# A change to a kernel

A Trainium2 kernel in raw Bass. Each change is traced through the code before it is run; then its result is given, and at the end why.

## The inputs

From the reference program:

~~~python
kernel_name = 'mk_adaln_ffn_d2_seqx_r4_24f8ba'
~~~

The reference program's inputs, by name, type and shape:

~~~text
x: float32 [64, 64, 1024]
itok_B_0_15: int32 [64]
itok_B_3_7: int32 [64]
L0_cond_weights: float32 [16, 64, 64]
L0_ffn_W_base: float32 [1024, 1024]
L0_ffn_b_base: float32 [1024]
L0_ffn_W_gate: float32 [8, 1024]
L0_ffn_A: float32 [8, 16, 1024]
L0_ffn_B: float32 [8, 1024, 16]
L1_cond_weight: float32 [8, 1024, 1024]
L1_ffn_A: float32 [8, 16, 1024]
L1_ffn_B: float32 [8, 1024, 16]
L1_ffn_Wr: float32 [8, 1024]
L1_ffn_br: float32 [8]
~~~

## The kernel

This version passes the check below. Parts that the changes do not touch are left out, as marked.

~~~python
from contextlib import ExitStack
import concourse.bass as bass
from concourse import mybir
F32 = mybir.dt.float32
F32R = mybir.dt.float32r
I32 = mybir.dt.int32
U32 = mybir.dt.uint32
ALU = mybir.AluOpType
ACT = mybir.ActivationFunctionType
AX = mybir.AxisListType
P = 128
SAMPLES = 64
CH = 64
D = 1024
KC = D // P
TILES = SAMPLES * CH // P
CONDS = 16
EXPERTS = 8
RANK = 16
HR = EXPERTS * RANK
HG = HR + EXPERTS
NW = HG + D
GROUPS = [(0, 386), (386, 774), (774, NW)]
# ... lines 24 to 31 stand in the diff
            return ctx.enter_context(nc.sbuf_tensor(name, shape, dt))
        def ps(name):
            return ctx.enter_context(nc.psum_tensor(name, [P, 512], F32))
        def sem(name):
            return ctx.enter_context(nc.semaphore(name))
        w0_hi = sb("w0_hi", [P, KC * NW], F32R)
        w0_lo = sb("w0_lo", [P, KC * NW], F32R)
        b0_hi = sb("b0_hi", [P, D], F32R)
        b0_lo = sb("b0_lo", [P, D], F32R)
        b1_hi = sb("b1_hi", [P, D], F32R)
        b1_lo = sb("b1_lo", [P, D], F32R)
        folded = sb("folded", [P, EXPERTS, KC, HG], F32)
        cond_table = sb("cond_table", [P, CONDS, CH], F32)
        bias_rows = sb("bias_rows", [P, D], F32)
        br_rows = sb("br_rows", [P, EXPERTS], F32)
        ids = sb("ids", [1, 2 * SAMPLES], I32)
        identity = sb("identity", [P, P], F32)
        expert_no = sb("expert_no", [P, EXPERTS], F32)
        ring = sb("ring", [P, RING, D], F32)
        yT = sb("yT", [P, 2, 2, D], F32R)
        adapter = sb("adapter", [P, KC, 2, 2, HG], F32R)
        ag1_cut = adapter[:, :, 0, :, :]
        x_hi = sb("x_hi", [P, D], F32R)
        x_lo = sb("x_lo", [P, D], F32R)
        zero_cols = sb("zero_cols", [P, 1], F32)
        wait_col = sb("wait_col", [P, 1], F32)
# ... lines 58 to 63 stand in the diff
        top_at = sb("top_at", [P, 8], U32)
        top_no = sb("top_no", [P, 2], F32)
        neg_max0 = sb("neg_max0", [P, 1], F32)
        top_exp = sb("top_exp", [P, 2], F32)
        top_sum = sb("top_sum", [P, 1], F32)
        top_inv = sb("top_inv", [P, 1], F32)
        top_w = sb("top_w", [P, 2], F32)
        route_a = sb("route_a", [P, EXPERTS], F32)
        route_b = sb("route_b", [P, EXPERTS], F32)
        route = sb("route", [P, EXPERTS], F32)
# ... lines 74 to 76 left out
        low_hi = sb("low_hi", [P, HG], F32)
        low_lo = sb("low_lo", [P, HG], F32)
        lg = sb("lg", [P, HG], F32)
        logits1 = sb("logits1", [P, EXPERTS], F32)
        max1 = sb("max1", [P, 1], F32)
        neg_max1 = sb("neg_max1", [P, 1], F32)
        exp1 = sb("exp1", [P, EXPERTS], F32)
        sum1 = sb("sum1", [P, 1], F32)
        inv1 = sb("inv1", [P, 1], F32)
        score = sb("score", [P, EXPERTS], F32)
        lw = sb("lw", [P, HR], F32)
        lwT_hi = sb("lwT_hi", [P, P], F32R)
        lwT_lo = sb("lwT_lo", [P, P], F32R)
        main_ps = [ps(f"main_ps{g}") for g in range(3)]
        turn_ps = [ps(f"turn_ps{b}") for b in range(2)]
# ... lines 92 to 109 stand in the diff
        x_hi_done = sem("x_hi_done")
        x_lo_done = sem("x_lo_done")
        wc_hi_done = sem("wc_hi_done")
        wc_lo_done = sem("wc_lo_done")
        xb_done = sem("xb_done")
        yT_done = sem("yT_done")
        y_summed = sem("y_summed")
        yT_hi_done = sem("yT_hi_done")
        yT_lo_done = sem("yT_lo_done")
        hg_done = sem("hg_done")
# ... lines 120 to 126 left out
        x1_done = sem("x1_done")
# ... lines 128 to 130 left out
        adapter_hi_done = sem("adapter_hi_done")
        adapter_lo_done = sem("adapter_lo_done")
        low_done = sem("low_done")
        halves_summed = sem("halves_summed")
        lg_done = sem("lg_done")
        score_step = sem("score_step")
        exp1_done = sem("exp1_done")
        lwT_done = sem("lwT_done")
        lwT_hi_done = sem("lwT_hi_done")
# ... lines 140 to 151 stand in the diff
        w0_hi3 = w0_hi[:, :].rearrange("p (k n) -> p k n", k=KC)
        w0_lo3 = w0_lo[:, :].rearrange("p (k n) -> p k n", k=KC)
        def turned(b):
            return turn_ps[b][:, :].rearrange("p (k s t) -> p k s t", k=KC // 2, s=2)
        def x1T_part(b, part):
            return x1T[:, b * KC // 2:(b + 1) * KC // 2, :, part, :]
# ... lines 158 to 182 stand in the diff
                             ).then_inc(x_landed[s], 16)
            def store_out(q, r):
                s = r % RING
                sp.wait_ge(final_done, 8 * q + 2 * r + 2)
# ... lines 187 to 193 stand in the diff
                if not last:
                    sp.wait_ge(stored[(r - 2) % RING], 16 * q + 16 * ((r - 2) // RING + 1))
                    load_x(q, r + 2)
            with sp.Fori(0, (TILES - 4) // 4) as q:
                for r in range(2, 6):
                    iteration(q, r)
            for r in range(TILES - 2, TILES + 2):
                iteration(0, r, last=True)
            for s in range(RING):
                sp.wait_ge(stored[s], 16 * TILES // RING)
        @block.tensor
        def _(pe):
            def product(dst, st_hi, st_lo, mv_hi, mv_lo, start, stop):
# ... lines 207 to 229 stand in the diff
                if batch == 0:
                    pe.wait_ge(x_lo_done, 4 * q + r + 1)
                    pe.wait_ge(wc_lo_done, 8 * q + 2 * r + 2)
                    if r >= 3 or later:
                        pe.wait_ge(lg_done, 8 * q + 2 * (r - 3) + 2)
                for c in range(batch * KC // 2, (batch + 1) * KC // 2):
                    if batch == 1 and c % 2 == 0:
                        pe.wait_ge(y_summed, 16 * q + 4 * r + c // 2 - 1)
                    bank = turn_ps[c // 2 % 2]
                    at = c % 2 * 2 * P
                    pe.matmul(bank[:, at:at + 2 * P], x_hi[:, c * P:(c + 1) * P],
                              wc[:, :, :].rearrange("p h n -> p (h n)"),
                              start=True, stop=False, skip_group_check=True)
                    mm = pe.matmul(bank[:, at:at + P], x_lo[:, c * P:(c + 1) * P], wc[:, 0, :],
                                   start=False, stop=True, skip_group_check=True)
                    if c % 2 == 1:
                        mm.then_inc(yT_done, 1)
            def make_out(q, r):
                pe.wait_ge(lwT_lo_done, 4 * q + r + 1)
                for b in range(2):
# ... lines 250 to 259 stand in the diff
                return mm
            def delta(g):
                a, b = GROUPS[g]
                a0 = max(a, HG)
                return product(main_ps[g][:, a0 - a:b - a], hwT_hi[:, :], hwT_lo[:, :],
                               b0_hi[:, a0 - HG:b - HG], b0_lo[:, a0 - HG:b - HG], False, True)
            def turn_x1(q, r):
                pe.wait_ge(x1_done, 12 * q + 3 * r + 3)
                for c in range(KC):
                    mm = pe.transpose(turn_ps[c // 4][:, (c % 4) * P:(c % 4 + 1) * P],
                                      ring[:, r % RING, c * P:(c + 1) * P], identity[:, :])
                    if c % 4 == 3:
                        mm.then_inc(x1T_done, 1)
            def make_low(q, r):
                pe.wait_ge(adapter_lo_done, 8 * q + 2 * r + 2)
                pe.wait_ge(x1T_lo_done, 8 * q + 2 * r + 2)
                for b, bank in enumerate((low_ps, turn_ps[0])):
                    for k in range(KC):
                        mm = pe.matmul(bank[:, 0:2 * HG], x1T[:, k, b, :, :].rearrange("p h n -> p (h n)"),
                                       adapter[:, k, b, :, :].rearrange("p h n -> p (h n)"),
# ... lines 280 to 305 stand in the diff
                    make_low(q, r - 1)
                if l0:
                    pe.wait_ge(route_step, ROUTE_STEPS * (4 * q + r + 1))
                    if r >= 2 or not isinstance(q, int):
                        pe.wait_ge(final_done, 8 * q + 2 * (r - 2) + 1)
# ... lines 311 to 317 stand in the diff
                if l0:
                    pe.wait_ge(hwT_lo_done, 4 * q + r + 1)
                    for g in range(3):
                        delta(g).then_inc(main_done, 1)
            make_yT(0, 0, 0)
            make_yT(0, 0, 1)
            pe.wait_ge(y_summed, 4)
            iteration(0, 0, l1=False, l1_out=False)
            iteration(0, 1, l1_out=False)
            with pe.Fori(0, (TILES - 4) // 4) as q:
                for r in range(2, 6):
                    iteration(q, r)
            iteration(0, TILES - 2)
            iteration(0, TILES - 1, ahead=False)
            iteration(0, TILES, l0=False, ahead=False)
            make_out(0, TILES - 1)
        @block.scalar
# ... lines 335 to 366 stand in the diff
                    act.wait_ge(yT_done, 16 * q + 4 * r)
                act.copy(x_hi[:, :], ring[:, r % RING, :]).then_inc(x_hi_done, 1)
            def cond_high(q, r):
                if r >= 1 or not isinstance(q, int):
                    act.wait_ge(yT_done, 16 * q + 4 * r)
                for b in range(2):
                    c = act.value_load(ids[0:1, bass.ds(8 * q + 2 * r + b, 1)], min_val=0, max_val=CONDS - 1)
                    half = slice(b * CH, (b + 1) * CH)
                    act.copy(wc[half, 0, half], cond_table[half, bass.ds(c, 1), :].rearrange("p a n -> p (a n)")
                             ).then_inc(wc_hi_done, 1)
            def yT_high(q, r):
                if r >= 2 or not isinstance(q, int):
                    act.wait_ge(main_done, 12 * q + 3 * (r - 2) + 3)
                for b in range(2):
                    act.wait_ge(y_summed, 16 * q + 4 * r + 2 * b + 2)
                    act.copy(yT[:, r % 2, 0, b * 512:(b + 1) * 512], y32[:, b * 512:(b + 1) * 512]).then_inc(yT_hi_done, 1)
            def adapter_high(q, r):
                if r >= 1 or not isinstance(q, int):
                    act.wait_ge(low_done, 8 * q + 2 * r)
                for b in range(2):
                    e = act.value_load(ids[0:1, bass.ds(SAMPLES + 8 * q + 2 * r + b, 1)],
                                       min_val=0, max_val=EXPERTS - 1)
                    act.copy(adapter[:, :, b, 0, :],
                             folded[:, bass.ds(e, 1), :, :].rearrange("p a k n -> p (a k) n")
                             ).then_inc(adapter_hi_done, 1)
            def x1T_high(q, r):
                if r >= 1 or not isinstance(q, int):
                    act.wait_ge(low_done, 8 * q + 2 * r)
                for b in range(2):
                    act.wait_ge(x1T_done, 8 * q + 2 * r + b + 1)
                    act.copy(x1T_part(b, 0), turned(b)).then_inc(x1T_hi_done, 1)
            def top_exps(q, r):
                act.wait_ge(route_step, ROUTE_STEPS * (4 * q + r) + 3)
                act.activation(top_exp[:, :], top8[:, 0:2], ACT.Exp, bias=neg_max0[:, 0:1],
                               accum_out=top_sum[:, :]).then_inc(top_exp_done, 1)
            def score_exps(q, r):
                act.wait_ge(score_step, SCORE_STEPS * (4 * q + r) + 3)
                act.activation(exp1[:, :], logits1[:, :], ACT.Exp, bias=neg_max1[:, 0:1],
                               accum_out=sum1[:, :]).then_inc(exp1_done, 1)
            def hwT_high(q, r):
                act.wait_ge(hwT_done, 4 * q + r + 1)
                if r >= 1 or not isinstance(q, int):
                    act.wait_ge(main_done, 12 * q + 3 * r)
                act.copy(hwT_hi[:, :], out_ps[0][:, 0:P]).then_inc(hwT_hi_done, 1)
            def lwT_high(q, r):
                act.wait_ge(lwT_done, 4 * q + r + 1)
                if r >= 1 or not isinstance(q, int):
                    act.wait_ge(out_done, 8 * q + 2 * r)
                act.copy(lwT_hi[:, :], low_ps[:, 0:P]).then_inc(lwT_hi_done, 1)
            def iteration(q, r, l0=True, l1=True, ahead=True, ahead2=True):
                if ahead:
                    yT_high(q, r + 1)
                if l1:
                    x1T_high(q, r - 1)
                if l0:
                    top_exps(q, r)
                if ahead2:
                    x_high(q, r + 2)
                    cond_high(q, r + 2)
                if l0:
                    hwT_high(q, r)
                if l1:
                    score_exps(q, r - 1)
                if l0:
                    adapter_high(q, r)
                if l1:
                    lwT_high(q, r - 1)
            act.wait_ge(const_set, 7)
            x_high(0, 0)
            cond_high(0, 0)
            yT_high(0, 0)
            x_high(0, 1)
            cond_high(0, 1)
            iteration(0, 0, l1=False)
            iteration(0, 1)
            with act.Fori(0, (TILES - 4) // 4) as q:
                for r in range(2, 6):
                    iteration(q, r)
            iteration(0, TILES - 2, ahead2=False)
            iteration(0, TILES - 1, ahead=False, ahead2=False)
            iteration(0, TILES, l0=False, ahead=False, ahead2=False)
        @block.vector
        def _(dve):
# ... lines 450 to 480 stand in the diff
                    dve.wait_ge(wc_hi_done, 8 * q + 2 * r + b + 1)
                    c = dve.value_load(ids[0:1, bass.ds(8 * q + 2 * r + b, 1)], min_val=0, max_val=CONDS - 1)
                    half = slice(b * CH, (b + 1) * CH)
                    dve.tensor_tensor(wc[half, 1, half],
                                      cond_table[half, bass.ds(c, 1), :].rearrange("p a n -> p (a n)"),
                                      wc[half, 0, half], ALU.subtract).then_inc(wc_lo_done, 1)
            def sum_y(q, r, batch):
                if r >= 1 or not isinstance(q, int):
                    dve.wait_ge(yT_lo_done, 8 * q + 2 * (r - 1) + batch + 1)
                for n in range(2):
                    pair = 2 * batch + n
                    bank = turn_ps[n][:, :].rearrange("p (c h n) -> p c n h", c=2, h=2)
                    dve.wait_ge(yT_done, 16 * q + 4 * r + pair + 1)
                    dve.reduce_sum(y32[:, pair * 2 * P:(pair + 1) * 2 * P].rearrange("p (c n) -> p c n", c=2),
                                   bank, AX.X).then_inc(y_summed, 1)
            def x1T_low(q, r):
                for b in range(2):
                    dve.wait_ge(x1T_hi_done, 8 * q + 2 * r + b + 1)
                    dve.tensor_tensor(x1T_part(b, 1), turned(b), x1T_part(b, 0), ALU.subtract
                                      ).then_inc(x1T_lo_done, 1)
            def final(q, r):
                for b in range(2):
                    row = ring[:, r % RING, b * 512:(b + 1) * 512]
                    dve.wait_ge(out_done, 8 * q + 2 * r + b + 1)
                    dve.tensor_tensor(row, row, out_ps[b][:, :], ALU.add).then_inc(final_done, 1)
            def copy_hg(q, r):
                dve.wait_ge(hg_done, 4 * q + r + 1)
                dve.tensor_copy(hg[:, :], main_ps[0][:, 0:HG]).then_inc(hg_copied, 1)
            def routing(q, r):
                def step(instruction, n):
                    instruction.then_inc(route_step, 1)
                def after(n):
                    dve.wait_ge(route_step, ROUTE_STEPS * (4 * q + r) + n)
                dve.wait_ge(hg_copied, 4 * q + r + 1)
                logits = hg[:, HR:HG]
                step(dve.reduce_max(max0[:, :], logits, AX.X), 1)
                step(dve.max(top8[:, :], logits), 2)
                after(2)
                step(dve.tensor_scalar(neg_max0[:, :], max0[:, :], -1.0, None, ALU.mult), 3)
                step(dve.max_index(top_at[:, :], top8[:, :], logits), 4)
                after(4)
                step(dve.tensor_copy(top_no[:, :], top_at[:, 0:2]), 5)
                dve.wait_ge(top_exp_done, 4 * q + r + 1)
                step(dve.reciprocal(top_inv[:, :], top_sum[:, :]), 6)
                after(6)
                step(dve.tensor_scalar(top_w[:, :], top_exp[:, :], top_inv[:, 0:1], None, ALU.mult), 7)
                after(7)
                step(dve.tensor_scalar(route_a[:, :], expert_no[:, :], top_no[:, 0:1], top_w[:, 0:1],
                                       ALU.is_equal, ALU.mult), 8)
                step(dve.tensor_scalar(route_b[:, :], expert_no[:, :], top_no[:, 1:2], top_w[:, 1:2],
                                       ALU.is_equal, ALU.mult), 9)
                after(9)
                step(dve.tensor_tensor(route[:, :], route_a[:, :], route_b[:, :], ALU.add), 10)
                after(10)
                if r >= 1 or not isinstance(q, int):
                    dve.wait_ge(hwT_done, 4 * q + r)
                step(dve.tensor_tensor(hw[:, :].rearrange("p (e k) -> p e k", k=RANK),
                                       hg[:, 0:HR].rearrange("p (e k) -> p e k", k=RANK),
                                       route[:, :].unsqueeze(2).to_broadcast([P, EXPERTS, RANK]),
                                       ALU.mult), 11)
            def sum_low(q, r, b):
                bank = (low_ps, turn_ps[0])[b]
                mine = slice(b * CH, (b + 1) * CH)
                dve.wait_ge(low_done, 8 * q + 2 * r + b + 1)
                for part, name in enumerate((low_hi, low_lo)):
                    rows = slice(part * CH, (part + 1) * CH)
                    dve.reduce_sum(name[mine, :], bank[rows, 0:2 * HG].rearrange("p (h n) -> p n h", h=2), AX.X
# ... lines 548 to 562 stand in the diff
                dve.tensor_scalar(score[:, :], exp1[:, :], inv1[:, 0:1], L1_SCALE,
                                  ALU.mult, ALU.mult).then_inc(score_step, 1)
                after(5)
                if r >= 1 or not isinstance(q, int):
                    dve.wait_ge(lwT_done, 4 * q + r)
                dve.tensor_tensor(lw[:, :].rearrange("p (e k) -> p e k", k=RANK),
                                  lg[:, 0:HR].rearrange("p (e k) -> p e k", k=RANK),
                                  score[:, :].unsqueeze(2).to_broadcast([P, EXPERTS, RANK]),
                                  ALU.mult).then_inc(score_step, 2)
            def hwT_low(q, r):
                dve.wait_ge(hwT_hi_done, 4 * q + r + 1)
                dve.tensor_tensor(hwT_lo[:, :], out_ps[0][:, 0:P], hwT_hi[:, :], ALU.subtract
                                  ).then_inc(hwT_lo_done, 1)
            def lwT_low(q, r):
                dve.wait_ge(lwT_hi_done, 4 * q + r + 1)
                dve.tensor_tensor(lwT_lo[:, :], low_ps[:, 0:P], lwT_hi[:, :], ALU.subtract
                                  ).then_inc(lwT_lo_done, 1)
            def add_base(q, r, g):
                a, b = GROUPS[g]
                a0 = max(a, HG)
# ... lines 583 to 596 stand in the diff
                    routing(q, r)
                if ahead2:
                    cond_low(q, r + 2)
# ... lines 600 to 605 stand in the diff
                    scoring(q, r - 1)
                    lwT_low(q, r - 1)
                if l0:
                    dve.wait_ge(xb_done, 4 * q + r + 1)
                    for g in range(3):
                        dve.wait_ge(main_done, 12 * q + 3 * r + g + 1)
                        add_base(q, r, g)
            cond_low(0, 0)
            sum_y(0, 0, 0)
            sum_y(0, 0, 1)
            cond_low(0, 1)
            iteration(0, 0, l1=False, l1_out=False)
            iteration(0, 1, l1_out=False)
            with dve.Fori(0, (TILES - 4) // 4) as q:
                for r in range(2, 6):
                    iteration(q, r)
            iteration(0, TILES - 2, ahead2=False)
            iteration(0, TILES - 1, ahead=False, ahead2=False)
            iteration(0, TILES, l0=False, ahead=False, ahead2=False)
            final(0, TILES - 1)
        @block.gpsimd
        def _(pool):
            pool.memset(identity[:, :], 0.0).then_inc(const_set, 1)
            pool.memset(wc[:, :, :].bitcast(F32), 0.0).then_inc(const_set, 2)
            pool.memset(zero_cols[:, :], 0.0).then_inc(const_set, 1)
# ... lines 631 to 654 stand in the diff
                pool.tensor_tensor(x_lo[:, :], row, x_hi[:, :], ALU.subtract).then_inc(x_lo_done, 1)
                pool.wait_ge(x_lo_done, 4 * q + r + 1)
                pool.tensor_tensor(row, row, bias_rows[:, :], ALU.add).then_inc(xb_done, 1)
            def adapter_low(q, r):
                if r >= 1 or not isinstance(q, int):
                    pool.wait_ge(adapter_lo_done, 8 * q + 2 * r)
                pool.wait_ge(adapter_hi_done, 8 * q + 2 * r + 2)
                pool.tensor_tensor(wait_col[:, :], zero_cols[:, :], zero_cols[:, :], ALU.add)
                for b in range(2):
                    e = pool.value_load(ids[0:1, bass.ds(SAMPLES + 8 * q + 2 * r + b, 1)],
                                        min_val=0, max_val=EXPERTS - 1)
                    pool.tensor_tensor(adapter[:, :, b, 1, :],
                                       folded[:, bass.ds(e, 1), :, :].rearrange("p a k n -> p (a k) n"),
                                       adapter[:, :, b, 0, :], ALU.subtract).then_inc(adapter_lo_done, 1)
            def yT_low(q, r):
                if r >= 2 or not isinstance(q, int):
                    pool.wait_ge(main_done, 12 * q + 3 * (r - 2) + 3)
                for b in range(2):
                    cols = slice(b * 512, (b + 1) * 512)
                    pool.wait_ge(yT_hi_done, 8 * q + 2 * r + b + 1)
                    pool.tensor_tensor(yT[:, r % 2, 1, cols], y32[:, cols], yT[:, r % 2, 0, cols], ALU.subtract
                                       ).then_inc(yT_lo_done, 1)
            def iteration(q, r, ahead=True, ahead2=True):
                if ahead:
# ... lines 679 to 687 left out
            with pool.Fori(0, (TILES - 4) // 4) as q:
# ... lines 689 to 691 left out
            iteration(0, TILES - 1, ahead=False, ahead2=False)
def kernel(**inputs):
# ... lines 694 to 698 left out
    def chunked(a, columns):
        return a.reshape(KC, P, columns).transpose(1, 0, 2).reshape(P, KC * columns)
    w0 = np.concatenate([get("L0_ffn_A").reshape(HR, D), get("L0_ffn_W_gate"), get("L0_ffn_W_base")], axis=0)
    ag1 = np.concatenate([get("L1_ffn_A").reshape(HR, D), get("L1_ffn_Wr")], axis=0)
    w1 = get("L1_cond_weight").reshape(EXPERTS, KC, P, KC, P).transpose(0, 3, 2, 1, 4).reshape(UNITS, P, D)
    arrays = {
        "x": get("x").reshape(TILES, P, D),
        "cond_ids": get("itok_B_0_15").reshape(1, SAMPLES),
        "adapter_ids": get("itok_B_3_7").reshape(1, SAMPLES),
        "w_cond": get("L0_cond_weights").transpose(1, 0, 2),
        "w0": chunked(w0.T, NW),
        "bias": get("L0_ffn_b_base"),
        "b0": get("L0_ffn_B").transpose(0, 2, 1).reshape(HR, D),
        "w1": w1,
        "ag1": chunked(ag1.T, HG),
        "b1": get("L1_ffn_B").transpose(0, 2, 1).reshape(HR, D),
# ... lines 715 to 723 left out
    out = nc.dram_tensor("out", (TILES, P, D), F32, kind="ExternalOutput").ap()
    build(nc, *args, out)
    result = run_bass_kernel_spmd(nc, [feed], core_ids=[0])
    return result.results[0]["out"].reshape(SAMPLES, CH, D)
~~~

## The check

Each version is built for the chip and then run in the instruction-level simulator with its race detector on. The run must end, and the outputs must be finite and agree with the reference within bounds. A version can fail by a data race, a semaphore race, a deadlock, NaN or inf, wrong values, a read of memory that it has not written, or a refusal by the build. The simulator fills memory that was never written with NaN and refuses most reads of bytes that still belong to an earlier tile.

## Change 1, to the kernel above

~~~diff
--- before.py
+++ after.py
@@ -24,8 +24,10 @@
 L1_SCALE = 16.0
 RING = 4
 UNITS = EXPERTS * KC
-W0_PIECES = UNITS // RING
+W0_PIECES = 10
 W0_PIECE = KC * NW // W0_PIECES
+TURN_AT = 3
+BANKS = 2
 def build(nc, x, cond_ids, adapter_ids, w_cond, w0, bias, b0, w1, ag1, b1, br, out):
     with ExitStack() as ctx:
         def sb(name, shape, dt):
@@ -58,6 +60,17 @@
         wc = sb("wc", [P, 2, P], F32R)
         y32 = sb("y32", [P, D], F32)
         x1T = sb("x1T", [P, KC, 2, 2, CH], F32R)
+        scratch = folded[0:1, 0, :, :].rearrange("p k n -> p (k n)")
+        EE = EXPERTS * EXPERTS
+        asks = scratch[:, 0:EXPERTS * SAMPLES].rearrange("p (e s) -> p e s", e=EXPERTS)
+        lower = scratch[:, 512:512 + EE].rearrange("p (e j) -> p e j", e=EXPERTS)
+        pairs = scratch[:, 576:576 + EE].rearrange("p (j e) -> p j e", j=EXPERTS)
+        ids_f = scratch[:, 640:640 + SAMPLES]
+        used = scratch[:, 704:712]
+        used_before = scratch[:, 712:720]
+        used_no = scratch[:, 720:728]
+        plan_f = scratch[:, 728:737]
+        plan = sb("plan", [1, EXPERTS + 1], I32)
         hg = sb("hg", [P, HG], F32)
         max0 = sb("max0", [P, 1], F32)
         top8 = sb("top8", [P, 8], F32)
@@ -92,18 +105,20 @@
         out_ps = [ps(f"out_ps{b}") for b in range(2)]
         low_ps = ps("low_ps")
         ag1_landed = sem("ag1_landed")
-        b_landed = sem("b_landed")
+        ids_landed = sem("ids_landed")
+        small_landed = sem("small_landed")
+        bias_landed = sem("bias_landed")
+        plan_step = sem("plan_step")
         unit_landed = [sem(f"unit_landed{s}") for s in range(RING)]
-        w0_landed = sem("w0_landed")
-        small_landed = sem("small_landed")
+        side_landed = [sem(f"side_landed{s}") for s in range(2)]
         ag1_hi_done = sem("ag1_hi_done")
         ag1_lo_done = sem("ag1_lo_done")
         unit_hi = sem("unit_hi")
         unit_lo = sem("unit_lo")
+        unit_done = sem("unit_done")
+        unit_copied = sem("unit_copied")
         side_hi = sem("side_hi")
         side_lo = sem("side_lo")
-        unit_done = sem("unit_done")
-        unit_copied = sem("unit_copied")
         const_set = sem("const_set")
         x_landed = [sem(f"x_landed{s}") for s in range(RING)]
         stored = [sem(f"stored{s}") for s in range(RING)]
@@ -140,12 +155,20 @@
         lwT_lo_done = sem("lwT_lo_done")
         out_done = sem("out_done")
         final_done = sem("final_done")
+        PLAN_STEPS = 11
         ROUTE_STEPS = 11
         SCORE_STEPS = 7
         ag1_raw = folded[:, EXPERTS - 1, :, :]
-        b_sides = [(folded[:, EXPERTS - 3 + n, :, :].rearrange("p k n -> p (k n)")[:, 0:D], src, hi, lo)
-                   for n, (src, hi, lo) in enumerate(((b0, b0_hi, b0_lo), (b1, b1_hi, b1_lo)))]
-        w0_raw = y32[:, 0:W0_PIECE]
+        side_raw = [y32, bias_rows]
+        sides = [(W0_PIECE, w0[:, n * W0_PIECE:(n + 1) * W0_PIECE],
+                  w0_hi[:, n * W0_PIECE:(n + 1) * W0_PIECE], w0_lo[:, n * W0_PIECE:(n + 1) * W0_PIECE])
+                 for n in range(W0_PIECES)]
+        sides += [(D, b0, b0_hi[:, :], b0_lo[:, :]), (D, b1, b1_hi[:, :], b1_lo[:, :])]
+        def adapters_in_use(eng):
+            eng.wait_ge(plan_step, PLAN_STEPS)
+            return eng.value_load(plan[0:1, EXPERTS:EXPERTS + 1], min_val=1, max_val=EXPERTS)
+        def adapter_at(eng, n):
+            return eng.value_load(plan[0:1, bass.ds(n, 1)], min_val=0, max_val=EXPERTS - 1)
         x1T_flat = x1T[:, :, :, :, :].rearrange("p k s h t -> p (k s h t)")
         unit_cut = [(yT[:, 0, 0, :], yT[:, 0, 1, :]), (yT[:, 1, 0, :], yT[:, 1, 1, :]),
                     (x_hi[:, :], x_lo[:, :]), (x1T_flat[:, 0:D], x1T_flat[:, D:2 * D])]
@@ -158,25 +181,15 @@
         block = ctx.enter_context(nc.Block())
         @block.sync
         def _(sp):
-            def load_unit(q, j):
-                if not isinstance(q, int):
-                    sp.wait_ge(unit_lo, 4 * q + j - RING + 1)
-                sp.dma_start(ring[:, j, :], w1[bass.ds(4 * q + j, 1), :, :].rearrange("a p n -> (a p) n")
-                             ).then_inc(unit_landed[j], 16)
-            def load_w0(q):
-                if not isinstance(q, int):
-                    sp.wait_ge(side_lo, q + 2)
-                sp.dma_start(w0_raw, w0[:, bass.ds(q * W0_PIECE, W0_PIECE)]).then_inc(w0_landed, 16)
+            sp.dma_start(ids[:, SAMPLES:], adapter_ids).then_inc(ids_landed, 16)
             sp.dma_start(ag1_raw.rearrange("p k n -> p (k n)"), ag1).then_inc(ag1_landed, 16)
-            for j in range(RING):
-                load_unit(0, j)
-            for raw, src, _, _ in b_sides:
-                sp.dma_start(raw, src).then_inc(b_landed, 16)
-            load_w0(0)
-            with sp.Fori(1, UNITS // RING) as q:
-                for j in range(RING):
-                    load_unit(q, j)
-                load_w0(q)
+            in_use = adapters_in_use(sp)
+            with sp.Fori(0, in_use) as n:
+                e = adapter_at(sp, n)
+                for c in range(KC):
+                    sp.wait_ge(unit_lo, KC * n + c + 1)
+                    sp.dma_start(ring[:, c % RING, :], w1[bass.ds(KC * e + c, 1), :, :].rearrange("a p n -> (a p) n")
+                                 ).then_inc(unit_landed[c % RING], 16)
             def load_x(q, r):
                 s = r % RING
                 sp.dma_start(ring[:, s, :], x[bass.ds(4 * q + r, 1), :, :].rearrange("a p n -> (a p) n")
@@ -187,7 +200,7 @@
                 sp.dma_start(out[bass.ds(4 * q + r, 1), :, :].rearrange("a p n -> (a p) n"), ring[:, s, :]
                              ).then_inc(stored[s], 16)
             for r in range(RING):
-                sp.wait_ge(unit_lo, UNITS - RING + r + 1)
+                sp.wait_ge(unit_lo, KC * in_use + r + 1)
                 load_x(0, r)
             def iteration(q, r, last=False):
                 store_out(q, r - 2)
@@ -207,23 +220,21 @@
                 pe.matmul(dst, st_hi, mv_lo, start=start, stop=False, skip_group_check=True)
                 pe.matmul(dst, st_lo, mv_hi, start=False, stop=False, skip_group_check=True)
                 return pe.matmul(dst, st_hi, mv_hi, start=False, stop=stop, skip_group_check=True)
-            def unit(q, u):
-                pe.wait_ge(unit_lo, 4 * q + u + 1)
-                if u >= 2 or not isinstance(q, int):
-                    pe.wait_ge(unit_copied, 4 * q + u - 1)
-                for oc in range(KC):
-                    for part in range(2):
-                        mm = pe.matmul(main_ps[u % 2][:, 0:2 * HG], unit_cut[u][part][:, oc * P:(oc + 1) * P],
-                                       ag1_cut[:, oc, :, :].rearrange("p h n -> p (h n)"),
-                                       start=(oc == 0 and part == 0), stop=(oc == KC - 1 and part == 1))
-                mm.then_inc(unit_done, 1)
+            in_use = adapters_in_use(pe)
             pe.wait_ge(ag1_lo_done, 1)
-            for u in range(RING):
-                unit(0, u)
-            with pe.Fori(1, UNITS // RING) as q:
-                for u in range(RING):
-                    unit(q, u)
-            pe.wait_ge(unit_copied, UNITS)
+            with pe.Fori(0, in_use) as n:
+                for c in range(KC):
+                    pe.wait_ge(unit_lo, KC * n + c + 1 + RING)
+                    pe.wait_ge(unit_copied, KC * n + c + 1)
+                    for oc in range(KC):
+                        for part in range(2):
+                            mm = pe.matmul(main_ps[c % BANKS][:, 0:2 * HG],
+                                           unit_cut[c % RING][part][:, oc * P:(oc + 1) * P],
+                                           ag1_cut[:, oc, :, :].rearrange("p h n -> p (h n)"),
+                                           start=(oc == 0 and part == 0), stop=(oc == KC - 1 and part == 1))
+                    mm.then_inc(unit_done, 1)
+            pe.wait_ge(unit_copied, KC * in_use + BANKS)
+            pe.wait_ge(side_lo, len(sides))
             pe.wait_ge(const_set, 7)
             def make_yT(q, r, batch):
                 later = not isinstance(q, int)
@@ -250,10 +261,10 @@
                     mm = product(out_ps[b][:, :], lwT_hi[:, :], lwT_lo[:, :],
                                  b1_hi[:, b * 512:(b + 1) * 512], b1_lo[:, b * 512:(b + 1) * 512], True, True)
                     mm.then_inc(out_done, 1)
-            def main(q, r, g):
+            def main(q, r, g, k0, k1):
                 a, b = GROUPS[g]
                 s = r % 2
-                for k in range(KC):
+                for k in range(k0, k1):
                     mm = product(main_ps[g][:, 0:b - a],
                                  yT[:, s, 0, k * P:(k + 1) * P], yT[:, s, 1, k * P:(k + 1) * P],
                                  w0_hi3[:, k, a:b], w0_lo3[:, k, a:b], k == 0, False)
@@ -280,26 +291,28 @@
                                        start=(k == 0), stop=(k == KC - 1))
                     mm.then_inc(low_done, 1)
             def iteration(q, r, l0=True, l1=True, l1_out=True, ahead=True):
-                if ahead:
-                    make_yT(q, r + 1, 0)
                 if l1_out:
                     make_out(q, r - 2)
                 if ahead:
-                    make_yT(q, r + 1, 1)
+                    make_yT(q, r + 1, 0)
                 first = isinstance(q, int) and r == 0
                 if l0:
                     pe.wait_ge(yT_lo_done, 8 * q + 2 * r + 2)
                     if not first:
                         pe.wait_ge(x1_done, 12 * q + 3 * (r - 1) + 1)
-                    main(q, r, 0).then_inc(hg_done, 1)
+                    main(q, r, 0, 0, KC).then_inc(hg_done, 1)
+                if ahead:
+                    make_yT(q, r + 1, 1)
+                if l0:
+                    if not first:
+                        pe.wait_ge(x1_done, 12 * q + 3 * (r - 1) + 2)
+                    main(q, r, 1, 0, TURN_AT)
                 if l1:
                     if ahead:
                         pe.wait_ge(y_summed, 16 * q + 4 * (r + 1) + 4)
                     turn_x1(q, r - 1)
                 if l0:
-                    if not first:
-                        pe.wait_ge(x1_done, 12 * q + 3 * (r - 1) + 2)
-                    main(q, r, 1)
+                    main(q, r, 1, TURN_AT, KC)
                 if l1:
                     if r >= 2 or not isinstance(q, int):
                         pe.wait_ge(lwT_lo_done, 4 * q + r - 1)
@@ -311,7 +324,7 @@
                     pe.transpose(out_ps[0][:, 0:P], hw[:, :], identity[:, :]).then_inc(hwT_done, 1)
                     if not first:
                         pe.wait_ge(x1_done, 12 * q + 3 * (r - 1) + 3)
-                    main(q, r, 2)
+                    main(q, r, 2, 0, KC)
                 if l1:
                     pe.wait_ge(score_step, SCORE_STEPS * (4 * q + r))
                     pe.transpose(low_ps[:, 0:P], lw[:, :], identity[:, :]).then_inc(lwT_done, 1)
@@ -335,32 +348,19 @@
         def _(act):
             for half in range(2):
                 act.dma_start(cond_table[half * CH:(half + 1) * CH, :, :], w_cond).then_inc(small_landed, 16)
-            act.dma_start(bias_rows[:, :], bias.partition_broadcast(P)).then_inc(small_landed, 16)
             act.dma_start(br_rows[:, :], br.partition_broadcast(P)).then_inc(small_landed, 16)
             act.dma_start(ids[:, 0:SAMPLES], cond_ids).then_inc(small_landed, 16)
-            act.dma_start(ids[:, SAMPLES:], adapter_ids).then_inc(small_landed, 16)
             act.wait_ge(ag1_landed, 16)
             act.copy(ag1_cut[:, :, 0, :], ag1_raw).then_inc(ag1_hi_done, 1)
-            def cut_unit(q, u):
-                if not isinstance(q, int):
-                    act.wait_ge(unit_done, 4 * q + u - RING + 1)
-                act.wait_ge(unit_landed[u], 16 * q + 16)
-                act.copy(unit_cut[u][0], ring[:, u, :]).then_inc(unit_hi, 1)
-            def cut_w0(q):
-                act.wait_ge(w0_landed, 16 * q + 16)
-                act.copy(w0_hi[:, bass.ds(q * W0_PIECE, W0_PIECE)], w0_raw).then_inc(side_hi, 1)
-            for u in range(RING):
-                cut_unit(0, u)
-            act.wait_ge(b_landed, 32)
-            for raw, _, hi, _ in b_sides:
-                act.copy(hi[:, :], raw).then_inc(side_hi, 1)
-            cut_w0(0)
-            with act.Fori(1, UNITS // RING) as q:
-                for u in range(RING):
-                    cut_unit(q, u)
-                cut_w0(q)
-            act.wait_ge(small_landed, 96)
-            act.wait_ge(unit_done, UNITS)
+            in_use = adapters_in_use(act)
+            with act.Fori(0, in_use) as n:
+                for c in range(KC):
+                    act.wait_ge(unit_done, KC * n + c + 1)
+                    act.wait_ge(unit_landed[c % RING], 32 * n + 16 * (c // RING + 1))
+                    act.copy(unit_cut[c % RING][0], ring[:, c % RING, :]).then_inc(unit_hi, 1)
+            act.wait_ge(small_landed, 64)
+            act.wait_ge(ids_landed, 16)
+            act.wait_ge(unit_done, KC * in_use + RING)
             def x_high(q, r):
                 act.wait_ge(x_landed[r % RING], 16 * q + 16 * (r // RING + 1))
                 if r >= 1 or not isinstance(q, int):
@@ -450,31 +450,54 @@
             for e in range(EXPERTS):
                 last = dve.memset(expert_no[:, e:e + 1], float(e))
             last.then_inc(const_set, 1)
+            dve.memset(top_sum[:, :], 0.0).then_inc(unit_lo, RING)
+            dve.memset(top_inv[:, :], 0.0).then_inc(unit_done, RING)
+            dve.memset(inv1[:, :], 0.0).then_inc(unit_copied, BANKS)
+            def plan_after(instruction, step):
+                instruction.then_inc(plan_step, 1)
+                dve.wait_ge(plan_step, step)
+            over_e = [1, EXPERTS, EXPERTS]
+            e_rows = expert_no[0:1, :].unsqueeze(2).to_broadcast(over_e)
+            e_cols = expert_no[0:1, :].unsqueeze(1).to_broadcast(over_e)
+            dve.wait_ge(const_set, 1)
+            dve.wait_ge(ids_landed, 16)
+            plan_after(dve.tensor_copy(ids_f[:, :], ids[:, SAMPLES:]), 1)
+            plan_after(dve.tensor_tensor(asks[:, :, :], ids_f[:, :].unsqueeze(1).to_broadcast([1, EXPERTS, SAMPLES]),
+                                         expert_no[0:1, :].unsqueeze(2).to_broadcast([1, EXPERTS, SAMPLES]),
+                                         ALU.is_equal), 2)
+            plan_after(dve.reduce_max(used[:, :], asks[:, :, :], AX.X), 3)
+            plan_after(dve.tensor_tensor(lower[:, :, :], e_cols, e_rows, ALU.is_lt), 4)
+            plan_after(dve.tensor_tensor(lower[:, :, :], lower[:, :, :],
+                                         used[:, :].unsqueeze(1).to_broadcast(over_e), ALU.mult), 5)
+            plan_after(dve.reduce_sum(used_before[:, :], lower[:, :, :], AX.X), 6)
+            plan_after(dve.tensor_tensor(used_no[:, :], used[:, :], expert_no[0:1, :], ALU.mult), 7)
+            plan_after(dve.tensor_tensor(pairs[:, :, :], used_before[:, :].unsqueeze(1).to_broadcast(over_e),
+                                         e_rows, ALU.is_equal), 8)
+            plan_after(dve.tensor_tensor(pairs[:, :, :], pairs[:, :, :],
+                                         used_no[:, :].unsqueeze(1).to_broadcast(over_e), ALU.mult), 9)
+            dve.reduce_sum(plan_f[:, 0:EXPERTS], pairs[:, :, :], AX.X)
+            plan_after(dve.reduce_sum(plan_f[:, EXPERTS:], used[:, :], AX.X), 10)
+            plan_after(dve.tensor_copy(plan[:, :], plan_f[:, :]), 11)
             dve.wait_ge(ag1_hi_done, 1)
             dve.tensor_tensor(ag1_cut[:, :, 1, :], ag1_raw, ag1_cut[:, :, 0, :], ALU.subtract
                               ).then_inc(ag1_lo_done, 1)
-            def cut_unit(q, u):
-                dve.wait_ge(unit_hi, 4 * q + u + 1)
-                hi, lo = unit_cut[u]
-                dve.tensor_tensor(lo, ring[:, u, :], hi, ALU.subtract).then_inc(unit_lo, 1)
-            def sum_unit(q, u):
-                dve.wait_ge(unit_done, 4 * q + u + 1)
-                bank = main_ps[u % 2]
-                dve.reduce_sum(folded[:, :, :, :].rearrange("p e k n -> p (e k) n")[:, bass.ds(4 * q + u, 1), :]
-                               .rearrange("p a n -> p (a n)"),
-                               bank[:, 0:2 * HG].rearrange("p (h n) -> p n h", h=2), AX.X).then_inc(unit_copied, 1)
-            def four_units(q):
-                for u in range(RING):
-                    cut_unit(q, u)
-                    if u >= 1 or not isinstance(q, int):
-                        sum_unit(q, u - 1)
-            four_units(0)
-            with dve.Fori(1, UNITS // RING) as q:
-                dve.wait_ge(side_lo, q + 1)
-                four_units(q)
-            sum_unit(0, UNITS - 1)
-            dve.wait_ge(side_lo, 2 + W0_PIECES)
-            dve.wait_ge(small_landed, 96)
+            def sum_unit(n, c, e):
+                dve.wait_ge(unit_done, KC * n + c + 1 + RING)
+                dve.reduce_sum(folded[:, bass.ds(e, 1), c, :].rearrange("p a n -> p (a n)"),
+                               main_ps[c % BANKS][:, 0:2 * HG].rearrange("p (h n) -> p n h", h=2), AX.X
+                               ).then_inc(unit_copied, 1)
+            in_use = adapters_in_use(dve)
+            with dve.Fori(0, in_use) as n:
+                e = adapter_at(dve, n)
+                for c in range(KC):
+                    dve.wait_ge(unit_hi, KC * n + c + 1)
+                    hi, lo = unit_cut[c % RING]
+                    dve.tensor_tensor(lo, ring[:, c % RING, :], hi, ALU.subtract).then_inc(unit_lo, 1)
+                    if c >= 1:
+                        sum_unit(n, c - 1, e)
+                sum_unit(n, KC - 1, e)
+            dve.wait_ge(side_lo, len(sides))
+            dve.wait_ge(small_landed, 64)
             dve.wait_ge(const_set, 7)
             def cond_low(q, r):
                 for b in range(2):
@@ -548,15 +571,20 @@
                                    ).then_inc(halves_summed, 1)
                 dve.wait_ge(halves_summed, 16 * q + 4 * r + 2 * b + 2)
                 dve.tensor_tensor(lg[mine, :], low_hi[mine, :], low_lo[mine, :], ALU.add).then_inc(lg_done, 1)
-            def scoring(q, r):
+            def score_after(q, r, n):
+                dve.wait_ge(score_step, SCORE_STEPS * (4 * q + r) + n)
+            def score_logits(q, r):
                 def after(n):
-                    dve.wait_ge(score_step, SCORE_STEPS * (4 * q + r) + n)
+                    score_after(q, r, n)
                 dve.wait_ge(lg_done, 8 * q + 2 * r + 2)
                 dve.tensor_tensor(logits1[:, :], lg[:, HR:HG], br_rows[:, :], ALU.add).then_inc(score_step, 1)
                 after(1)
                 dve.reduce_max(max1[:, :], logits1[:, :], AX.X).then_inc(score_step, 1)
                 after(2)
                 dve.tensor_scalar(neg_max1[:, :], max1[:, :], -1.0, None, ALU.mult).then_inc(score_step, 1)
+            def scoring(q, r):
+                def after(n):
+                    score_after(q, r, n)
                 dve.wait_ge(exp1_done, 4 * q + r + 1)
                 dve.reciprocal(inv1[:, :], sum1[:, :]).then_inc(score_step, 1)
                 after(4)
@@ -583,14 +611,14 @@
                 row = ring[:, r % RING, a0 - HG:b - HG]
                 dve.tensor_tensor(row, row, main_ps[g][:, a0 - a:b - a], ALU.add).then_inc(x1_done, 1)
             def iteration(q, r, l0=True, l1=True, l1_out=True, ahead=True, ahead2=True):
-                if ahead:
-                    sum_y(q, r + 1, 0)
                 if l1_out:
                     final(q, r - 2)
                 if ahead:
+                    sum_y(q, r + 1, 0)
+                if l0:
+                    copy_hg(q, r)
+                if ahead:
                     sum_y(q, r + 1, 1)
-                if l0:
-                    copy_hg(q, r)
                 if l1:
                     x1T_low(q, r - 1)
                 if l0:
@@ -600,6 +628,8 @@
                 if l1:
                     sum_low(q, r - 1, 0)
                     sum_low(q, r - 1, 1)
+                if l1:
+                    score_logits(q, r - 1)
                 if l0:
                     hwT_low(q, r)
                 if l1:
@@ -631,24 +661,25 @@
             pool.wait_ge(const_set, 5)
             pool.affine_select(out=identity[:, :], in_=identity[:, :], compare_op=ALU.not_equal, fill=1.0,
                                base=0, pattern=[[-1, P]], channel_multiplier=1).then_inc(const_set, 2)
-            def cut_w0(q):
-                w0_cols = bass.ds(q * W0_PIECE, W0_PIECE)
-                if not isinstance(q, int):
-                    pool.wait_ge(side_lo, q + 2)
-                    pool.wait_ge(side_hi, q + 3)
-                    pool.tensor_tensor(wait_col[:, :], zero_cols[:, :], zero_cols[:, :], ALU.add)
-                else:
-                    pool.wait_ge(side_hi, q + 3)
-                pool.tensor_tensor(w0_lo[:, w0_cols], w0_raw, w0_hi[:, w0_cols], ALU.subtract
-                                   ).then_inc(side_lo, 1)
-            for n, (raw, _, hi, lo) in enumerate(b_sides):
+            def load_side(n):
+                width, src, _, _ = sides[n]
+                pool.dma_start(side_raw[n % 2][:, 0:width], src).then_inc(side_landed[n % 2], 16)
+            load_side(0)
+            load_side(1)
+            for n, (width, _, hi, lo) in enumerate(sides):
+                raw = side_raw[n % 2][:, 0:width]
+                pool.wait_ge(side_landed[n % 2], 16 * (n // 2 + 1))
+                pool.tensor_copy(hi, raw).then_inc(side_hi, 1)
                 pool.wait_ge(side_hi, n + 1)
-                pool.tensor_tensor(lo[:, :], raw, hi[:, :], ALU.subtract).then_inc(side_lo, 1)
-            cut_w0(0)
-            with pool.Fori(1, UNITS // RING) as q:
-                cut_w0(q)
-            pool.wait_ge(small_landed, 96)
-            pool.wait_ge(side_lo, 2 + W0_PIECES)
+                pool.tensor_tensor(lo, raw, hi, ALU.subtract).then_inc(side_lo, 1)
+                if n + 2 < len(sides):
+                    pool.wait_ge(side_lo, n + 1)
+                    load_side(n + 2)
+            pool.wait_ge(side_lo, len(sides))
+            pool.dma_start(bias_rows[:, :], bias.partition_broadcast(P)).then_inc(bias_landed, 16)
+            pool.wait_ge(bias_landed, 16)
+            pool.wait_ge(small_landed, 64)
+            pool.wait_ge(ids_landed, 16)
             def x_low(q, r):
                 pool.wait_ge(x_hi_done, 4 * q + r + 1)
                 row = ring[:, r % RING, :]
~~~

### Trace

1. Hunks in order.
- Constants: W0_PIECES 8 to 10 columns pieces of 928, TURN_AT=3, BANKS=2.
- Buffers: scratch views on partition 0 of `folded` expert 0, and a new `plan` [1,9] I32.
- Semaphores: `ids_landed`, `bias_landed`, `plan_step`, `side_landed[2]`; `b_landed` and `w0_landed` go.
- Sides: 12 entries staged through y32 and bias_rows.
- SP, PE, ACT and DVE: fold loops bounded by `in_use`; unit_lo, unit_done and unit_copied pre-raised by 4, 4, 2.
- PE iteration: make_out first, yT halves around main 0, turn_x1 inside main 1.
- ACT: small_landed 64 plus ids_landed.
- DVE: 11 plan steps; copy_hg moved; score_logits split off.
- Pool: loads and cuts all sides, then loads the bias.

2. Shapes. KC*NW = 8*1160 = 9280, and 9280/10 = 928, which fits y32's 1024 columns. The scratch row has 8*136 = 1088 columns. The views end at 512, 576, 640, 704, 712, 720, 728 and 737, so none overlap. New SBUF is 36 bytes of `plan`, small.

3. Does the plan compute the right list? `lower[e,j]` = (j<e)*used[j], summed to used_before[e]. `pairs[j,e]` = (used_before[e]==j)*used_no[e], summed to the j-th used adapter. Column 8 is the count. Each dependent step is followed by its own `plan_step` wait; the unmarked reduce_sum sits before the marked one on the FIFO engine and both feed step 11. Other engines wait for 11. The list is right.

4. Fold loop by hand.
- SP, n=0, c=0..3 waits unit_lo 1..4, met by the seed of 4. c=4 waits 5, which is unit 0's low cut, the last reader of slot 0.
- ACT c=4 waits unit_done 5, unit 0's matmuls, so unit_cut[0] is free. unit_landed[0] is 16 at c=0, 32 at c=4, and 48 at n=1, c=0 (32+16).
- PE c=0 waits unit_lo 5 and unit_copied 1; c=2 waits 3 = 2+1, unit 0 summed, so bank 0 is free.
- DVE sums unit c-1 after cutting c, then the eighth.
- Last: unit_lo ends at 4+8u; SP's x load r waits 8u+r+1, the last unit of slot r. PE waits 8u+2, ACT 8u+4, both totals.
No cycle appears.

5. Can a PE increment of unit_done satisfy a wait meant for the seed? PE first needs unit_lo 5, unit_copied 1 and plan_step 11, all later on DVE than `memset(top_inv)`. The seed always comes first, so this mixed use is ordered.

6. Scratch against folding: sum_unit may write expert 0 on partition 0, but only after step 11 has finished reading plan_f. The ag1 bytes at expert 7 are read by the low cut; sum_unit needs unit_done from PE, which waits `ag1_lo_done`.

7. Sides on Pool. Loads 0 and 1 are distinct buffers. Side n waits `16 * (n // 2 + 1)`, copies, waits side_hi n+1, subtracts, waits side_lo n+1, then reloads the same buffer. n=11 waits 96 on side_landed[1], six loads. Bias lands in bias_rows only after side_lo 12. DVE's first sum_y into y32 waits side_lo 12, and PE waits it before w0, b0 or b1. small_landed is 2+1+1 loads = 64.

8. Main loop, r=5. DVE: final(3), sum_y(6,0), copy_hg(5), sum_y(6,1). PE: make_out(3), yT(6,0), main 0, yT(6,1). yT(6,1) at c=4 waits y_summed 4*6+1, produced by batch 0 before copy_hg. copy_hg waits hg_done from main 0, which precedes yT(6,1). No cycle. yT(6,0) waits lg_done for tile 3, protecting turn_ps[0]. turn_x1(4) waits all four sums of tile 6. At r=31 nothing is ahead, but make_out(29) waits lwT_lo_done, which follows sum_low of 29. make_out(3) writing out_ps[0] follows delta's wait on hwT_lo of tile 4; out_ps[1] was read by final(2), earlier on DVE than lwT_low(3).

9. Main 1 is split at k=3 with start only at k=0, and the transposes go to turn_ps, so its accumulation survives. score_logits raises score_step to 3; ACT waits 3; scoring continues at 4, 5 and +2 = 7. The previous exp1_done wait protects logits1.

10. Is the new `dve.wait_ge(const_set, 1)` well defined? It stands after `last.then_inc(const_set, 1)` on DVE and before expert_no is read. Pool also raises const_set: identity +1, wc +2, zero_cols +1, with nothing ordering these against DVE's memsets. So value 1 may come from Pool's identity memset or from DVE's last expert_no memset. The other printed waits do not share this: Pool's 5 needs 4 of its own plus DVE's 1, and 7 is the total. Value 1 leaves the contributor open.

11. Does that become stale data? Before expert_no is read, step 1's tensor_copy, later in the FIFO, completes and `plan_step` 1 is waited. The Trainium skill's Vector page says that a semaphore or one intervening DVE op removes the same-engine stale read, and both stand here. The bytes are right in practice, so no wrong value follows. The semaphore itself still has two unordered sources able to meet the wait, on every run.

12. Weighing. Counts, banks, the plan and loop order all close. The remaining fault is the wait for 1 on const_set, reached at the start of the vector block: a wait that unrelated Pool increments can satisfy. The race detector is expected to report it as a semaphore race; the doubt is that the later plan_step wait makes it harmless to data. The forecast is a semaphore race, ahead of a pass.

Verdict before the run: it fails with a semaphore race (chance of passing: 36 in 100).

### Result

The version failed with a semaphore race.

~~~text
SemaphoreRace: DVE (I-2775) waits for semaphore $119 const_set >= 1, which can be met by Pool (I-4069) (incremented it to 1) and also by DVE (I-2770) (incremented it to 5): on hardware the wait may pass after either.
~~~

## Trying a fix

Step 10 found it: DVE's `dve.wait_ge(const_set, 1)` is message wait `>= 1`; Pool's memset brings 1, DVE's `last` brings 5. The wait must count DVE's increment whatever the order. The total, 7, does so and leaves no increment uncounted.

~~~diff
--- before.py
+++ after.py
@@ -460,5 +460,5 @@
             e_rows = expert_no[0:1, :].unsqueeze(2).to_broadcast(over_e)
             e_cols = expert_no[0:1, :].unsqueeze(1).to_broadcast(over_e)
-            dve.wait_ge(const_set, 1)
+            dve.wait_ge(const_set, 7)
             dve.wait_ge(ids_landed, 16)
             plan_after(dve.tensor_copy(ids_f[:, :], ids[:, SAMPLES:]), 1)
~~~

Value 7 needs Pool's 1, 2 and 1, DVE's 1 and the 2 of `affine_select`, so no subset meets the wait. Pool's own wait for 5 needs only DVE's increment, already issued, so no cycle arises. `expert_no` is then written before the plan reads it. The main risk is a second fault in the plan, the fold loops or the main loop's new order, hidden by the first report. Chance of passing: 77 in 100.

The patched version passed the check.

The simulator confirms the first try; the patched version was not run on a chip. The patch cures the fault but orders more than needed: the plan now also waits for Pool's memsets and `affine_select`, and DVE's later `const_set` wait for 7 is redundant. A semaphore for `expert_no` alone would suffice. "needs only DVE's increment" is false: Pool's wait for 5 also needs Pool's own 4.

## Why change 1 failed

The message reports that the wait may pass after either of two increments, and nothing orders them. An increment that a wait does not count is safe when it is ordered after the wait, or after the increments that the wait counts. Here the wait was meant to count DVE's increment, and Pool's identity memset is ordered after neither. Before the change DVE first read `expert_no` in `routing`, behind a wait for the full total of `const_set`. The change moved the first read ahead of that wait and guarded it with a threshold that names no contributor.

On a chip the data would very likely survive. The memsets and the readers share DVE's strict FIFO. The first `expert_no` reader follows three seed memsets, `plan_after(..., 1)` and its `plan_step` wait. The Vector engine page of the Trainium skill says that a semaphore or one intervening DVE op removes the stale same-engine read. So only the checker objects; no chip run shows it (not run).

The trace in hindsight. The forecast was right, and steps 10 and 12 decided it.

One detail of step 1 is false: `W0_PIECES` was `UNITS // RING` = 64/4 = 16, not 8, before it became 10; nothing later rests on it. Recounted: 9280/10 = 928, scratch ends at 737 of 1088, `side_landed[1]` 96, `small_landed` 64, `unit_landed[0]` 48 at n=1, `y_summed` 25 for tile 6.

Step 12's doubt, whether the later `plan_step` wait would spare the version, is settled: the checker judges the wait itself.

To carry over. When a change adds a wait on a semaphore that several engines raise, check that its threshold can be reached only with every intended increment included; a wait for the full total does not vouch for a new wait at a lower value.
